# A change to a kernel

A Trainium2 kernel in raw Bass. Each change is traced through the code before it is run; then its result is given, and at the end why.

## The inputs

From the reference program:

~~~python
kernel_name = 'mk_dlrm_tower_d1_rec_r8_09a21f'
~~~

The reference program's inputs, by name, type and shape:

~~~text
dense_ctx: float32 [1024, 16]
ids: int32 [1024, 32]
tbl_0: float32 [1000, 64]
tbl_1: float32 [1000, 64]
tbl_2: float32 [12500, 64]
tbl_3: float32 [1250, 64]
tbl_4: float32 [125000, 64]
tbl_5: float32 [125000, 64]
tbl_6: float32 [1000, 64]
tbl_7: float32 [1250, 64]
tbl_8: float32 [125000, 64]
tbl_9: float32 [1000, 64]
tbl_10: float32 [12500, 64]
tbl_11: float32 [12500, 64]
tbl_12: float32 [1000, 64]
tbl_13: float32 [1250, 64]
tbl_14: float32 [1250, 64]
tbl_15: float32 [1250, 64]
tbl_16: float32 [12500, 64]
tbl_17: float32 [12500, 64]
tbl_18: float32 [1250, 64]
tbl_19: float32 [1000, 64]
tbl_20: float32 [1250, 64]
tbl_21: float32 [12500, 64]
tbl_22: float32 [12500, 64]
tbl_23: float32 [1000, 64]
tbl_24: float32 [1250, 64]
tbl_25: float32 [1250, 64]
tbl_26: float32 [12500, 64]
tbl_27: float32 [1000, 64]
tbl_28: float32 [1000, 64]
tbl_29: float32 [1000, 64]
tbl_30: float32 [1000, 64]
tbl_31: float32 [1000, 64]
W_top1: float32 [512, 512]
b_top1: float32 [512]
W_top2: float32 [512, 256]
b_top2: float32 [256]
W_top3: float32 [256, 1]
L0_rec_W: float32 [496, 64, 64]
~~~

## The kernel

This version passes the check below. Parts that the changes do not touch are left out, as marked.

~~~python
from contextlib import ExitStack
import numpy as np
import concourse.bass as bass
from concourse import mybir
ALU = mybir.AluOpType
ACT = mybir.ActivationFunctionType
AX = mybir.AxisListType
F32 = mybir.dt.float32
P = 128
B = 1024
F = 32
D = 64
FP = F // 2
BANK = 512
QB = 256
QUARTERS = B // QB
QT = QB // P
TILES = B // P
NPAIR = F * (F - 1) // 2
NCTX = 16
CHUNKS = 4
SUMS = 64
H1, H2 = 512, 256
MLP_SUMS = H1 // P + H2 // P + 1
# ... lines 25 to 39 stand in the diff
    return first_pair(i) + j - i - 1
def w_base(m):
    return sum(F - 2 * a for a in range(m))
W_COLUMNS = w_base(FP)
def row_chunks(m):
    return [] if m > 10 else {3: [12, 8], 2: [12, 7], 1: [12, 8], 0: [12, 7]}.get(m, [12])
# ... lines 46 to 63 stand in the diff
                else:
                    columns.append(("columns", q, (single, (m, ks[-1]))))
# ... lines 66 to 84 stand in the diff
                    m = x[2] + 2 * g + 1 - r
                    index[z_row(2 * a + g // 2) + r, g % 2] = pair(2 * m, 2 * m + 1)
            continue
        for half, (m, k) in enumerate(x[2]):
            for odd in (0, 1):
                for j in (0, 1):
                    index[z_row(2 * a + odd) + j, half] = pair(2 * m + odd, 2 * k + j)
    of = np.zeros(2 * P, np.int32)
    for n, (m, c) in enumerate(ROW_UNITS):
        for odd in (0, 1):
            for j in range(8):
                of[16 * n + 8 * odd + j] = pair(2 * m + odd, 2 * c + j)
# ... lines 97 to 175 stand in the diff
    with ctx:
        def sb(name, shape, dt=F32):
            return ctx.enter_context(nc.sbuf_tensor(name, shape, dt))
        def sem(name):
            return ctx.enter_context(nc.semaphore(name))
        ids_sb = sb("ids_sb", [P, TILES, F], mybir.dt.int32)
        w1_index_sb = sb("w1_index_sb", [P, CHUNKS], mybir.dt.int32)
        rows = sb("rows", [P, 2 * QT, F * D])
        w_sb = sb("w_sb", [P, W_COLUMNS, D])
        X = sb("X", [P, 2 * FP, QB])
        column_products = sb("column_products", [P, COLUMN_PRODS, 2, BANK])
        row_products = sb("row_products", [P, ROW_PRODS, 2, BANK])
        ident = sb("ident", [P, P])
        ones_window = sb("ones_window", [P, 62])
        z_nat = sb("z_nat", [P, 2 * QT, 2 * P])
        z = sb("z", [P, CHUNKS, QB])
        h1 = sb("h1", [P, H1 // P, QB])
        h2 = sb("h2", [P, H2 // P, QB])
        y = sb("y", [1, QB])
        w1_sb = sb("w1_sb", [P, CHUNKS, H1])
        w2_sb = sb("w2_sb", [P, H1 // P, H2])
        w3_sb = sb("w3_sb", [P, H2 // P])
        b1_sb = sb("b1_sb", [P, H1 // P])
        b2_sb = sb("b2_sb", [P, H2 // P])
        left = ctx.enter_context(nc.psum_tensor("left", [P, RING, 2, BANK], F32))
        turned = ctx.enter_context(nc.psum_tensor("turned", [P, BANK], F32))
        z_sum = ctx.enter_context(nc.psum_tensor("z_sum", [P, BANK], F32))
        ids_loaded = sem("ids_loaded")
        index_loaded = sem("index_loaded")
        context_loaded = [sem(f"context_loaded{b}") for b in (0, 1)]
# ... lines 206 to 212 stand in the diff
        transposed = sem("transposed")
        copied = sem("copied")
        projected = sem("projected")
        multiplied = sem("multiplied")
        dve_summed = sem("dve_summed")
        act_summed = sem("act_summed")
        summed = sem("summed")
        z_copied = sem("z_copied")
        layer_summed = sem("layer_summed")
        layer_copied = sem("layer_copied")
        y_stored = sem("y_stored")
        slot, freed = {}, []
        turn, turn_freed = {}, []
        copies = {}
        for what, n in plan:
            if what == "work":
                slot[what, n] = len(freed)
                freed.append((multiplied, n + 1))
            elif what in ("x", "zT", "wT"):
                turn[what, n] = len(turn_freed)
                copies[what, n] = len(copies) + 1
                turn_freed.append((copied, len(copies)))
            elif what == "early":
                for piece in (0, 1):
                    slot[what, piece] = len(freed)
                    freed.append((layer_copied, MLP_SUMS * n + 2 * piece + 2))
            elif what == "layer1" and n[0] < QUARTERS - 1 and n[1] % 2 == 0 or what == "layer2" and n[1] == 0 or what == "layer3":
                turn[what, n] = len(turn_freed)
                turn_freed.append((layer_copied, MLP_SUMS * n[0] + {"layer1": n[1] + 2, "layer2": 6, "layer3": 7}[what]))
        def claim(eng, n):
            if n >= RING:
                eng.wait_ge(*freed[n - RING])
            return n % RING
# ... lines 246 to 269 stand in the diff
        def least_field(x):
            return min(m for m, k in x[2]) if x[0] == "columns" else x[3] if x[0] == "rows" else x[2]
        block = ctx.enter_context(nc.Block())
        @block.sync
        def _(sp):
            sp.dma_start(ids_sb[:, :, :], ids.rearrange("(t p) f -> p t f", p=P)).then_inc(ids_loaded, 16)
            for m in range(FP - 1, -1, -1):
                for i in (2 * m, 2 * m + 1):
                    if i < F - 1:
                        a, pairs, odd = first_pair(i), F - 1 - i, i % 2
                        column = w_base(m) + 1 + odd
                        sp.dma_start(w_sb[D * odd:D * odd + D, column:column + pairs, :],
                                     W[a:a + pairs].rearrange("p d e -> d p e")).then_inc(w_loaded[m], 16)
                if m == FP // 2:
                    sp.dma_start(w1_index_sb[:, :], w1_index).then_inc(index_loaded, 16)
            context = dense_ctx.rearrange("(q t p) f -> q p t f", p=P, t=QT)
            for q in (0, 1):
                sp.dma_start(z_nat[:, QT * q:QT * (q + 1), 2 * P - NCTX:], context[q]).then_inc(context_loaded[q], 16)
            sp.dma_start(w2_sb[:, :, :], W2.rearrange("(c p) n -> p c n", p=P)).then_inc(mlp_loaded, 16)
            with nc.allow_non_contiguous_dma(reason="a few hundred words"):
                sp.dma_start(w3_sb[:, :], W3.rearrange("(c p) n -> p (c n)", p=P)).then_inc(mlp_loaded, 16)
                sp.dma_start(b1_sb[:, :], b1.rearrange("(c p) -> p c", p=P)).then_inc(mlp_loaded, 16)
                sp.dma_start(b2_sb[:, :], b2.rearrange("(c p) -> p c", p=P)).then_inc(mlp_loaded, 16)
            for q in range(QUARTERS):
                sp.wait_ge(layer_copied, MLP_SUMS * (q + 1))
                sp.dma_start(out[q * QB:(q + 1) * QB, :].rearrange("b o -> o b"), y[:, :]).then_inc(y_stored, 16)
                if q + 2 < QUARTERS:
                    sp.dma_start(z_nat[:, q % 2 * QT:(q % 2 + 1) * QT, 2 * P - NCTX:],
                                 context[q + 2]).then_inc(context_loaded[q % 2], 16)
            sp.wait_ge(y_stored, 16 * QUARTERS)
        @block.gpsimd
        def _(pool):
            nc.gpsimd.memset(ident[:, :], 0.0).then_inc(ident_zeroed, 1)
            pool.wait_ge(ident_zeroed, 1)
            nc.gpsimd.affine_select(out=ident[:, :], in_=ident[:, :], compare_op=ALU.not_equal, fill=1.0, base=0,
                                    pattern=[[-1, P]], channel_multiplier=1).then_inc(ident_ready, 1)
            pool.wait_ge(ids_loaded, 16)
            for q in range(QUARTERS):
                if q >= 2:
                    pool.wait_ge(multiplied, work_of_quarter[q - 2])
                if q == 1:
                    pool.wait_ge(index_loaded, 16)
                    for c in range(CHUNKS):
                        pool.indirect_dma_start(
# ... lines 314 to 326 stand in the diff
            dve.wait_ge(window_ready, 1)
            nc.vector.memset(ones_window[0:D, 30:31], 1.0).then_inc(window_ready, 1)
            nc.vector.memset(ones_window[D:P, 31:32], 1.0).then_inc(window_ready, 1)
            def multiply(w):
                dve.wait_ge(projected, w + 1)
                x, s = work[w], slot["work", w] % RING
                q = x[1]
                if x[0] != "rows":
                    a = columns_before[w]
                    to, of = column_products[:, a % COLUMN_PRODS, :, :], left[:, s, :, :]
                    if a >= COLUMN_PRODS:
                        dve.wait_ge(summed, 2 * (a - COLUMN_PRODS + 1))
                    if x[0] == "own":
                        for r in (0, 1):
                            part, n = slice(D * r, D * r + D), q % 2 * FP + x[2] + 1 - r
                            ins = nc.vector.tensor_tensor(to[part].rearrange("p o (g b) -> p (o g) b", b=QB),
                                                          of[part].rearrange("p o (g b) -> p (o g) b", b=QB),
                                                          X[part, n:n + 7:2, :], ALU.mult)
                        ins.then_inc(multiplied, 1)
                        return
                    (m, k), (m2, k2) = x[2]
                    n = q % 2 * FP + k
                    if k == k2:
                        nc.vector.tensor_tensor(to.rearrange("p o (g b) -> p (o g) b", b=QB),
                                                of.rearrange("p o (g b) -> p (o g) b", b=QB),
                                                X[:, n:n + 1, :].to_broadcast([P, 4, QB]), ALU.mult).then_inc(multiplied, 1)
                    else:
                        nc.vector.tensor_tensor(to, of, X[:, n:n + 2, :].rearrange("p g b -> p (g b)").unsqueeze(1).to_broadcast(
                            [P, 2, BANK]), ALU.mult).then_inc(multiplied, 1)
                    return
                n = rows_before[w]
                if n >= ROW_PRODS:
                    wait_row_sums(dve, n - ROW_PRODS + 1)
                t, c = x[2] % (2 * QT), x[4]
                nc.vector.tensor_tensor(row_products[:, n % ROW_PRODS, :, :], left[:, s, :, :],
                                        rows[:, t:t + 1, 2 * D * c:2 * D * (c + 4)].to_broadcast([P, 2, BANK]),
                                        ALU.mult).then_inc(multiplied, 1)
            def row_sum(w):
                x, n = work[w], rows_before[w]
                dve.wait_ge(multiplied, w + 1)
                z_nat_free(dve, x[1])
                column = 16 * ROW_UNITS.index(x[3:5])
                nc.vector.tensor_reduce(z_nat[:, x[2] % (2 * QT), column:column + 16],
                                        row_products[:, n % ROW_PRODS, :, :].rearrange("p o (j d) -> p (o j) d", d=D),
                                        AX.X, ALU.add).then_inc(dve_summed, 1)
            for what, n in plan:
                if what == "work":
                    multiply(n)
                elif what == "rowsum":
                    row_sum(n)
# ... lines 377 to 390 stand in the diff
                    ins = nc.scalar.activation(w_sb[D:P, w_base(m) + 1, :], turned[0:D, D * i:D * (i + 1)], ACT.Copy)
                ins.then_inc(copied, 1)
            def row_sum(w, o):
                x, n = work[w], rows_before[w]
                act.wait_ge(multiplied, w + 1)
                z_nat_free(act, x[1])
                for j in range(8):
                    tile, column = x[2] % (2 * QT), 16 * ROW_UNITS.index(x[3:5]) + 8 * o + j
                    product = row_products[:, n % ROW_PRODS, o, j * D:(j + 1) * D]
                    ins = nc.scalar.activation(product, product, ACT.Copy, accum_out=z_nat[:, tile, column:column + 1])
                if o:
                    ins.then_inc(act_summed, 1)
            def z_free(q):
                if q:
                    act.wait_ge(layer_summed, MLP_SUMS * (q - 1) + H1 // P)
            def copy_z_sum(q):
                act.wait_ge(summed, SUMS * (q + 1))
                z_free(q)
                nc.scalar.activation(z[:, 0:2, :], z_sum[:, :].rearrange("p (c b) -> p c b", b=QB),
                                     ACT.Copy).then_inc(z_copied, 1)
            def copy_zT(q):
                act.wait_ge(transposed, copies["zT", q])
                z_free(q)
                nc.scalar.activation(z[:, 2:4, :], turned[:, :].rearrange("p (c b) -> p c b", b=QB),
                                     ACT.Copy).then_inc(copied, 1)
            def relu(what, q, n):
                act.wait_ge(mlp_loaded, 64)
                if what == "layer1":
                    bank = left[:, slot["early", n // 2] % RING, n % 2, 0:QB] if q == QUARTERS - 1 else turned[:, n % 2 * QB:n % 2 * QB + QB]
                    to, bias, sums = h1, b1_sb, n + 1
                else:
                    bank, to, bias, sums = turned[:, n * QB:n * QB + QB], h2, b2_sb, H1 // P + n + 1
                if what == "layer2" or q < QUARTERS - 1:
                    sums += 1 - n % 2
                act.wait_ge(layer_summed, MLP_SUMS * q + sums)
                nc.scalar.activation(to[:, n, :], bank, ACT.Relu, bias=bias[:, n:n + 1]).then_inc(layer_copied, 1)
            for what, n in plan:
                if what == "x":
                    copy_x(n)
                elif what == "wT":
                    copy_wT(n)
                elif what in ("rowsum0", "rowsum1"):
                    row_sum(n, what == "rowsum1")
                elif what == "sum" and n % SUMS == SUMS - 1:
                    copy_z_sum(n // SUMS)
                elif what == "zT":
                    copy_zT(n)
                elif what in ("layer1", "layer2") and n[1] % 2:
                    relu(what, n[0], n[1] - 1)
                    relu(what, *n)
                elif what == "layer3":
                    act.wait_ge(layer_summed, MLP_SUMS * (n[0] + 1))
                    if n[0]:
                        act.wait_ge(y_stored, 16 * n[0])
                    nc.scalar.activation(y[:, :], turned[0:1, 0:QB], ACT.Copy).then_inc(layer_copied, 1)
# ... lines 446 to 461 stand in the diff
            def transpose_w(n):
                claim_turned(pe, turn["wT", n])
                for i, m in enumerate(range(15 - 8 * n, 7 - 8 * n, -2)):
                    pe.wait_ge(w_loaded[m], 32 if m < FP - 1 else 16)
                    ins = nc.tensor.transpose(turned[0:D, D * i:D * (i + 1)], w_sb[0:D, w_base(m) + 1, :], ident[0:D, 0:D])
# ... lines 467 to 473 stand in the diff
                        column = QB * c + P * t
                        ins = nc.tensor.transpose(turned[:, column:column + P], z_nat[:, q % 2 * QT + t, P * c:P * c + P], ident[:, :])
                ins.then_inc(transposed, 1)
            def weights(odd, m, k, n):
                column = w_base(m) + 2 * (k - m)
                return w_sb[D * odd:D * odd + D, column:column + n, :].rearrange("p a e -> p (a e)")
# ... lines 480 to 489 stand in the diff
                if x[0] == "columns":
                    for g, (m, k) in enumerate(x[2]):
                        for odd in (0, 1):
                            ins = nc.tensor.matmul(left[:, s, odd, QB * g:QB * (g + 1)], weights(odd, m, k, 2),
                                                   X[D * odd:D * odd + D, q % 2 * FP + m, :], start=True, stop=True)
                elif x[0] == "rows":
                    t, m, c = x[2] % QT, x[3], x[4]
                    for odd in (0, 1):
                        ins = nc.tensor.matmul(left[:, s, odd, :], X[D * odd:D * odd + D, q % 2 * FP + m, P * t:P * (t + 1)],
                                               weights(odd, m, c, 8), start=True, stop=True)
                else:
                    pe.wait_ge(copied, copies["wT", 1 - x[2] // 8])
                    for g in range(4):
                        for o in (0, 1):
                            m, part, to = x[2] + 2 * g + o, slice(D * o, D * o + D), slice(D - D * o, P - D * o)
                            ins = nc.tensor.matmul(left[to, s, g // 2, g % 2 * QB:(g % 2 + 1) * QB], w_sb[part, w_base(m) + 1, :],
                                                   X[part, q % 2 * FP + m, :], start=True, stop=True)
                ins.then_inc(projected, 1)
            def reduce(v):
                w = column_work[v // 2]
                if v == 0:
                    pe.wait_ge(window_ready, 3)
                pe.wait_ge(multiplied, w + 1)
                if v % SUMS == 0 and v:
                    pe.wait_ge(z_copied, v // SUMS)
                r, t = v % 4, v % SUMS // 4
                nc.tensor.matmul(z_sum[32 * r:32 * r + 32, :], ones_window[:, 30 - 2 * t:62 - 2 * t],
                                 column_products[:, v // 2 % COLUMN_PRODS, v % 2, :],
                                 start=(t == 0), stop=(t == SUMS // 4 - 1)).then_inc(summed, 1)
            def layer1(q, n, chunks, begins, ends):
                pe.wait_ge(w1_loaded, 16 * CHUNKS)
                if 2 in chunks:
                    pe.wait_ge(copied, copies["zT", q])
                if 0 in chunks:
                    pe.wait_ge(z_copied, q + 1)
                if q == QUARTERS - 1:
                    use = slot["early", n // 2]
                    bank = left[:, claim(pe, use) if begins and n % 2 == 0 else use % RING, n % 2, 0:QB]
                else:
                    if n % 2 == 0:
                        claim_turned(pe, turn["layer1", (q, n)])
                    bank = turned[:, n % 2 * QB:n % 2 * QB + QB]
                for c in chunks:
                    ins = nc.tensor.matmul(bank, w1_sb[:, c, n * P:(n + 1) * P], z[:, c, :],
                                           start=(begins and c == chunks[0]), stop=(ends and c == chunks[-1]))
                if ends:
                    ins.then_inc(layer_summed, 1)
            def layer2(q, n):
                pe.wait_ge(mlp_loaded, 64)
                if n == 0:
                    claim_turned(pe, turn["layer2", (q, n)])
                for c in range(H1 // P):
                    if n == 0:
                        pe.wait_ge(layer_copied, MLP_SUMS * q + c + 1)
                    ins = nc.tensor.matmul(turned[:, n * QB:(n + 1) * QB], w2_sb[:, c, n * P:(n + 1) * P], h1[:, c, :],
                                           start=(c == 0), stop=(c == H1 // P - 1))
                ins.then_inc(layer_summed, 1)
            def layer3(q):
                claim_turned(pe, turn["layer3", (q, 0)])
                for c in range(H2 // P):
                    pe.wait_ge(layer_copied, MLP_SUMS * q + H1 // P + c + 1)
                    ins = nc.tensor.matmul(turned[0:1, 0:QB], w3_sb[:, c:c + 1], h2[:, c, :],
                                           start=(c == 0), stop=(c == H2 // P - 1))
                ins.then_inc(layer_summed, 1)
            column_work = [w for w, x in enumerate(work) if x[0] != "rows"]
            for what, n in plan:
                if what == "x":
                    transpose_x(n)
                elif what == "work":
                    project(n)
                elif what == "sum":
                    reduce(n)
                elif what == "zT":
                    transpose_z(n)
                elif what == "wT":
                    transpose_w(n)
                elif what == "early":
                    for i in range(H1 // P):
                        layer1(n, i, [2, 3], True, False)
                elif what == "layer1":
                    layer1(*n, *(([0, 1], False, True) if n[0] == QUARTERS - 1 else ([2, 3, 0, 1], True, True)))
                elif what == "layer2":
                    layer2(*n)
                elif what == "layer3":
                    layer3(n[0])
def kernel(**inputs):
# ... lines 576 to 579 left out
    def given(name, a):
        a = np.ascontiguousarray(a)
        arrays[f"in_{name}_dram"] = a
        return nc.dram_tensor(f"in_{name}_dram", a.shape, mybir.dt.from_np(a.dtype), kind="ExternalInput").ap()
    tables = [given(f"tbl_{f}", inputs[f"tbl_{f}"]) for f in range(F)]
    args = [given(n, inputs[n]) for n in ("L0_rec_W", "W_top1", "b_top1", "W_top2", "b_top2", "W_top3")]
    ctx_and_ids = [given(n, inputs[n]) for n in ("dense_ctx", "ids")]
    index = given("w1_rows", w1_rows())
    out = nc.dram_tensor("out_0_dram", (B, 1), F32, kind="ExternalOutput").ap()
    dlrm_tower(nc, *ctx_and_ids, tables, *args, index, out)
    r = _run(nc, [arrays], core_ids=[0])
    return r.results[0]["out_0_dram"]
~~~

## The check

Each version is built for the chip and then run in the instruction-level simulator with its race detector on. The run must end, and the outputs must be finite and agree with the reference within bounds. A version can fail by a data race, a semaphore race, a deadlock, NaN or inf, wrong values, a read of memory that it has not written, or a refusal by the build. The simulator fills memory that was never written with NaN and refuses most reads of bytes that still belong to an earlier tile.

## Change 1, to the kernel above

~~~diff
--- before.py
+++ after.py
@@ -25,15 +25,15 @@
 RING = 3
 LAG = 2
 TURN = 8
-COLUMN_PRODS = 7
-ROW_PRODS = 4
-FIRST_BATCHES = [4, 2] + [1] * 10
-SECOND_BATCHES = [4, 2, 2, 2, 2, 2, 2]
-X_AHEAD = 6
-X_APART = 4
-MLP_AT = [("zT", 5), (("layer1", 0), 10), (("layer1", 1), 11), (("layer1", 2), 17), (("layer1", 3), 18),
-          (("layer2", 0), 25), (("layer2", 1), 26), (("layer3", 0), 32)]
-EARLY = range(10, 3, -1)
+COLUMN_PRODS = 6
+ROW_PRODS = 5
+BATCHES = [2, 2, 2, 1, 1, 1, 1, 2, 2, 2]
+MLP_STAGES = [("zT", 0), ("layer1", 0), ("layer1", 1), ("layer1", 2), ("layer1", 3), ("layer2", 0), ("layer2", 1), ("layer3", 0)]
+MLP_APART = 3
+WORK, OWN, SUM, SET, TRANSPOSE, LAYER, SWITCH, RELOAD = 0.87, 1.85, 0.215, 0.15, 0.12, 1.72, 0.1, 0.12
+MULTIPLY, ROWSUM_DVE, ROWSUM_ACT, COPY, RELU, SIGNAL = 1.23, 1.23, 3.9, 0.6, 0.47, 0.12
+GATHER, LANDING, W_FIRST, W_PAIR = 5.0, 9.5, 6.0, 0.1
+ACT_SLACK, DVE_SLACK, MARGIN, NEAR, LAST_LEAD = 0.5, 0.6, 1.0, 0.3, 0.15
 def first_pair(i):
     return sum(F - 1 - a for a in range(i))
 def pair(i, j):
@@ -46,18 +46,14 @@
 def column_groups(m):
     return [k for k in range(m + 1, FP) if not any(c <= k < c + 4 for c in row_chunks(m))]
 ROW_UNITS = [(m, c) for m in range(FP - 1, -1, -1) for c in row_chunks(m)]
-def merged(a, b):
-    placed = [((i + 0.5) / len(c), x) for c in (a, b) for i, x in enumerate(c)]
-    return [x for _, x in sorted(placed, key=lambda p: p[0])]
 def make_work():
-    work = [("rows", 0, 0, m, c) for m in EARLY for c in row_chunks(m)]
-    begin = {}
+    columns, rows = [], []
     for q in range(QUARTERS):
         single = None
         for m in range(FP - 1, -1, -1):
-            begin[q, m] = len(work)
             ks = column_groups(m)
-            columns = []
+            if m % 8 == 0:
+                columns.append(("own", q, m))
             if len(ks) % 2:
                 if single is None:
                     single = (m, ks[-1])
@@ -66,19 +62,15 @@
                     single = None
                 ks = ks[:-1]
             columns += [("columns", q, ((m, k), (m, k + 1))) for k in reversed(ks[::2])]
-            rows = [("rows", q, QT * q + t, m, c) for c in row_chunks(m) for t in range(QT)]
-            rows = [x for x in rows if x not in work[:len(EARLY)]]
-            if m % 8 == 0:
-                columns.insert(0, ("own", q, m))
-            work += rows + columns if (q, m) == (QUARTERS - 1, 0) else merged(rows, columns)
-    return work, begin
-def column_slots():
-    return [w for w in make_work()[0] if w[1] == 0 and w[0] != "rows"]
+            rows += [("rows", q, QT * q + t, m, c) for c in row_chunks(m) for t in range(QT)]
+    return columns, rows
+COLUMN_PIECES = len(make_work()[0]) // QUARTERS
+ROW_PIECES = len(make_work()[1]) // QUARTERS
 def z_row(v):
     return 32 * (v % 4) + 2 * (v % SUMS // 4)
 def w1_rows():
     index = np.zeros((P, CHUNKS), np.int32)
-    for a, x in enumerate(column_slots()):
+    for a, x in enumerate(make_work()[0][:COLUMN_PIECES]):
         if x[0] == "own":
             for g in range(4):
                 for r in (0, 1):
@@ -97,79 +89,212 @@
     of[2 * P - NCTX:] = NPAIR + np.arange(NCTX)
     index[:, 2:] = of.reshape(2, P).T
     return index
-def summed_by_dve(n, rows_in_all):
-    return n % 3 == 0 or n >= rows_in_all - 2
+def make_batches():
+    batches = []
+    for q in range(QUARTERS):
+        m = FP
+        for n in BATCHES if q == 0 else [2] * (FP // 2):
+            batches.append((q, list(range(m - 1, m - 1 - n, -1))))
+            m -= n
+    return batches
+class Order:
+    def __init__(self):
+        self.columns, self.rows = make_work()
+        self.batches = make_batches()
+        self.plan, self.work = [], []
+        self.pe = self.dve = self.act = self.bank = 0.0
+        self.fill = None
+        self.end = []
+        self.left = [0.0] * RING
+        self.column_work, self.row_work, self.waiting = [], [], []
+        self.row_end, self.sum_end, self.z_end = {}, {}, {}
+        self.sums = self.batch = 0
+        self.x_ready = {}
+        self.mlp, self.stage, self.mlp_ready, self.mlp_work = 0, 0, 0.0, -99
+        self.w_ready, t = {}, W_FIRST
+        for m in range(FP - 1, -1, -1):
+            t += (2 * (F - 1 - 2 * m) - 1) * W_PAIR
+            self.w_ready[m] = t
+    def done(self, q):
+        return len(self.column_work) >= COLUMN_PIECES * (q + 1) and len(self.row_work) >= ROW_PIECES * (q + 1)
+    def landed(self, q, m):
+        if q < 2:
+            return GATHER * (FP * q + FP - m) + LANDING
+        if not self.done(q - 2):
+            return None
+        begin = max(GATHER * FP * q, max(e for e, x in zip(self.end, self.work) if x[1] == q - 2))
+        return max(begin + GATHER * (FP - m), GATHER * (FP * q + FP - m)) + LANDING
+    def on_pe(self, what, begin, length):
+        late = begin > self.pe + 0.01
+        self.pe = max(begin, self.pe) + (SWITCH if what != self.fill else RELOAD if late else 0) + length
+        self.fill = what
+    def on_act(self, length):
+        self.act = max(self.act, self.pe + SIGNAL) + length
+        return self.act
+    def by_act(self, n):
+        self.act = max(self.act, self.end[self.row_work[n]] + SIGNAL) + ROWSUM_ACT
+        self.row_end[n] = self.act
+        self.plan += [("rowsum0", self.row_work[n]), ("rowsum1", self.row_work[n])]
+    def by_dve(self, n):
+        self.dve = max(self.dve, self.end[self.row_work[n]] + SIGNAL) + ROWSUM_DVE
+        self.row_end[n] = self.dve
+        self.plan.append(("rowsum", self.row_work[n]))
+    def sum_rows(self, now, limit):
+        while self.waiting:
+            ready = self.end[self.row_work[self.waiting[0]]] + SIGNAL
+            if max(self.act, ready) <= now + ACT_SLACK:
+                self.by_act(self.waiting.pop(0))
+            elif max(self.dve, ready) + ROWSUM_DVE <= limit + DVE_SLACK:
+                self.by_dve(self.waiting.pop(0))
+            else:
+                return
+    def force_rows(self):
+        n = self.waiting.pop(0)
+        ready = self.end[self.row_work[n]] + SIGNAL
+        (self.by_dve if max(self.dve, ready) + ROWSUM_DVE <= max(self.act, ready) + ROWSUM_ACT else self.by_act)(n)
+    def x_candidate(self):
+        if self.batch < len(self.batches):
+            q, fields = self.batches[self.batch]
+            rows = self.landed(q, fields[-1])
+            if rows is not None:
+                return max(rows, self.bank) + SIGNAL
+        return None
+    def sum_candidate(self):
+        a = self.sums // 2
+        if a + TURN // 2 > len(self.column_work) or self.end[self.column_work[a + TURN // 2 - 1]] + SIGNAL > self.pe + NEAR:
+            return None
+        q = self.sums // SUMS
+        return max(self.pe, self.z_end[q - 1] + SIGNAL) if self.sums % SUMS == 0 and q else self.pe
+    def mlp_candidate(self):
+        q = self.mlp
+        if q == QUARTERS or q == QUARTERS - 1 and self.stage:
+            return None
+        what, n = MLP_STAGES[self.stage]
+        if what == "zT":
+            rows = ROW_PIECES * (q + 1)
+            if len(self.row_work) < rows or any(r < rows for r in self.waiting):
+                return None
+            ready = max(self.row_end[r] for r in range(rows))
+        elif (what, n) == ("layer1", 0):
+            if q not in self.z_end:
+                return None
+            ready = max(self.z_end[q], self.mlp_ready)
+        else:
+            ready = self.mlp_ready
+        if n % 2 == 0:
+            if len(self.work) - self.mlp_work < MLP_APART:
+                return None
+            ready = max(ready, self.bank)
+        return max(ready + SIGNAL + NEAR, self.pe)
+    def column_candidate(self):
+        n = len(self.column_work)
+        if n == len(self.columns) or n >= COLUMN_PRODS and 2 * (n - COLUMN_PRODS) + 1 not in self.sum_end:
+            return None
+        kind, q, of = self.columns[n]
+        ms = [m for m, k in of] if kind == "columns" else range(of, of + 8)
+        if (q, min(ms)) not in self.x_ready:
+            return None
+        ready = max(self.x_ready[q, min(ms)], self.left[len(self.work) % RING]) + SIGNAL
+        return max([self.pe, ready] + [self.w_ready[m] for m in ms])
+    def row_candidate(self):
+        n = len(self.row_work)
+        if n == len(self.rows):
+            return None
+        q, m = self.rows[n][1], self.rows[n][3]
+        if (q, m) not in self.x_ready or q > len(self.column_work) // COLUMN_PIECES + 1 or q - 2 >= self.mlp and self.stage == 0:
+            return None
+        ready = max(self.x_ready[q, m], self.left[len(self.work) % RING]) + SIGNAL
+        if n >= ROW_PRODS:
+            if n - ROW_PRODS not in self.row_end:
+                return None
+            ready = max(ready, self.row_end[n - ROW_PRODS] - WORK)
+        return max(self.pe, ready, self.w_ready[m])
+    def take_x(self, begin):
+        q, fields = self.batches[self.batch]
+        self.on_pe("x", begin, SET + 2 * len(fields) * TRANSPOSE)
+        self.plan.append(("x", self.batch))
+        self.bank = self.on_act(COPY)
+        for m in fields:
+            self.x_ready[q, m] = self.bank
+        self.batch += 1
+    def take_sum(self, begin):
+        self.on_pe("sum", begin, TURN * SUM)
+        for v in range(self.sums, self.sums + TURN):
+            self.plan.append(("sum", v))
+            self.sum_end[v] = self.pe
+        self.sums += TURN
+        if self.sums % SUMS == 0:
+            self.z_end[self.sums // SUMS - 1] = self.on_act(COPY)
+    def take_mlp(self, begin):
+        what, n = MLP_STAGES[self.stage]
+        self.on_pe("x", begin, {"zT": SET + 4 * TRANSPOSE, "layer3": LAYER / 2}.get(what, LAYER))
+        self.plan.append((what, self.mlp if what == "zT" else (self.mlp, n)))
+        if what in ("zT", "layer3") or n % 2:
+            self.bank = self.mlp_ready = self.on_act(COPY if what in ("zT", "layer3") else 2 * RELU)
+            self.mlp_work = len(self.work)
+        else:
+            self.mlp_ready = self.pe
+        self.stage += 1
+        if self.stage == len(MLP_STAGES):
+            self.mlp, self.stage = self.mlp + 1, 0
+    def take_work(self, x, begin):
+        length = OWN if x[0] == "own" else WORK
+        self.on_pe(x[0] == "own", begin, length)
+        self.sum_rows(max(begin, self.pe - length), self.pe + SIGNAL)
+        w, n = len(self.work), len(self.row_work)
+        begin = max(self.dve, self.pe + SIGNAL)
+        if x[0] == "rows" and n >= ROW_PRODS:
+            begin = max(begin, self.row_end[n - ROW_PRODS])
+        self.dve = begin + (2 if x[0] == "own" else 1) * MULTIPLY
+        self.work.append(x)
+        self.end.append(self.dve)
+        self.left[w % RING] = self.dve
+        self.plan.append(("work", w))
+        if x[0] == "rows":
+            self.waiting.append(n)
+            self.row_work.append(w)
+        else:
+            self.column_work.append(w)
+    def next(self):
+        found = {"x": self.x_candidate(), "sum": self.sum_candidate(), "mlp": self.mlp_candidate(),
+                 "row": self.row_candidate(), "column": self.column_candidate()}
+        found = {what: begin for what, begin in found.items() if begin is not None}
+        if not found:
+            if self.waiting:
+                self.force_rows()
+                return True
+            return False
+        delay = {what: begin + (MARGIN if what == "x" else 0) for what, begin in found.items()}
+        soon = max(self.pe + NEAR / 2, min(delay.values()) + NEAR / 6)
+        found = {what: begin for what, begin in found.items() if delay[what] <= soon}
+        if "x" in found:
+            self.take_x(found["x"])
+        elif "sum" in found:
+            self.take_sum(found["sum"])
+        elif "mlp" in found:
+            self.take_mlp(found["mlp"])
+        else:
+            ahead = len(self.row_work) / ROW_PIECES - len(self.column_work) / COLUMN_PIECES
+            lead = LAST_LEAD if len(self.row_work) >= ROW_PIECES * (QUARTERS - 1) else 0
+            if "row" in found and ("column" not in found or ahead <= lead):
+                self.take_work(self.rows[len(self.row_work)], found["row"])
+            else:
+                self.take_work(self.columns[len(self.column_work)], found["column"])
+        return True
 def make_plan():
-    work, begin = make_work()
-    batches, need = [], []
-    for t, sizes in ((0, FIRST_BATCHES), (1, SECOND_BATCHES)):
-        m = FP
-        for n in sizes:
-            fields = list(range(m - 1, m - 1 - n, -1))
-            batches.append((0, fields, [t]))
-            need.append(begin[0, fields[0]] if t else next((w for w, x in enumerate(work) if x[3] in fields), 0)
-                        if fields[0] in EARLY or fields[-1] in EARLY else 0 if fields[0] > 10 else len(EARLY))
-            m -= n
-    for q in range(1, QUARTERS):
-        for m in range(FP - 1, 0, -2):
-            batches.append((q, [m, m - 1], [0, 1]))
-            need.append(begin[q, m])
-    at, later = {}, len(work) + X_APART
-    for n in range(len(batches) - 1, -1, -1):
-        q, fields, ts = batches[n]
-        w = need[n]
-        if q or 1 in ts:
-            w = max(min(w - (X_AHEAD if q else 2), later - (X_APART if q else 1)), 0)
-            w = max(w, len(EARLY) - 1) if not q else w
-        later = w
-        at.setdefault(w, []).insert(0, n)
-    slots = [w for w, x in enumerate(work) if x[0] != "rows"]
-    row_work = [w for w, x in enumerate(work) if x[0] == "rows"]
-    stages = {}
-    for q in range(1, QUARTERS):
-        for what, n in MLP_AT:
-            stages[begin[q, FP - 1] + n] = (what, q - 1) if what == "zT" else (what[0], (q - 1, what[1]))
-    own = [w for w, x in enumerate(work) if x[0] == "own"]
-    plan, sums, waiting = [], 0, []
-    def row_sums(most):
-        while len(waiting) > most:
-            plan.append(("rowsum", waiting.pop(0)))
-    def sum_up_to(n):
-        nonlocal sums
-        while sums < n:
-            plan.append(("sum", sums))
-            sums += 1
-    for w, x in enumerate(work):
-        if w in (own[0] - 3, own[1] - 3):
-            plan.append(("wT", 0 if w == own[0] - 3 else 1))
-        plan += [("x", n) for n in at.get(w, [])]
-        if w in stages:
-            if stages[w][0] == "zT":
-                row_sums(0)
-            plan.append(stages[w])
-        if w in at or w in stages:
-            row_sums(max(len(waiting) - 1, 0))
-        if w in row_work and row_work.index(w) >= ROW_PRODS:
-            row_sums(sum(v > row_work[row_work.index(w) - ROW_PRODS] for v in waiting))
-        plan.append(("work", w))
-        for back, half in ((1, 0), (2, 1)):
-            if w - back in row_work:
-                n = row_work.index(w - back)
-                if not summed_by_dve(n, len(row_work)):
-                    plan.append((f"rowsum{half}", w - back))
-                elif half == 0:
-                    waiting.append(w - back)
-        row_sums(1)
-        ready = 2 * sum(s <= w - LAG for s in slots)
-        if ready - sums >= TURN:
-            sum_up_to(sums + TURN)
-            row_sums(0)
-    row_sums(0)
-    plan += [("zT", QUARTERS - 1), ("early", QUARTERS - 1)]
-    sum_up_to(2 * len(slots))
-    last = QUARTERS - 1
+    order = Order()
+    while order.next():
+        pass
+    plan, last = order.plan, QUARTERS - 1
+    if ("zT", last) not in plan:
+        plan.append(("zT", last))
+    plan.append(("early", last))
+    plan += [("sum", v) for v in range(order.sums, SUMS * QUARTERS)]
     plan += [("layer1", (last, n)) for n in range(4)] + [("layer2", (last, n)) for n in range(2)] + [("layer3", (last, 0))]
-    return plan, work, batches
+    own = [w for w, x in enumerate(order.work) if x[0] == "own"][:2]
+    for n, w in enumerate(own):
+        plan.insert(plan.index(("work", w - 3)), ("wT", n))
+    return plan, order.work, order.batches
 def dlrm_tower(nc, dense_ctx, ids, tables, W, W1, b1, W2, b2, W3, w1_index, out):
     plan, work, batches = make_plan()
     ctx = ExitStack()
@@ -206,7 +331,7 @@
         w1_loaded = sem("w1_loaded")
         mlp_loaded = sem("mlp_loaded")
         w_loaded = [sem(f"w_loaded{m}") for m in range(FP)]
-        rows_gathered = [[sem(f"rows_gathered{t}_{m}") for m in range(FP)] for t in range(2 * QT)]
+        rows_gathered = [[sem(f"rows_gathered{b}_{m}") for m in range(FP)] for b in (0, 1)]
         ident_zeroed = sem("ident_zeroed")
         ident_ready = sem("ident_ready")
         window_ready = sem("window_ready")
@@ -246,24 +371,22 @@
         def claim_turned(eng, n):
             if n:
                 eng.wait_ge(*turn_freed[n - 1])
-        x_ready = {(q, m): copies["x", n] for n, (q, fields, ts) in enumerate(batches) for m in fields}
-        first_ready = {m: copies["x", n] for n, (q, fields, ts) in enumerate(batches) if ts == [0] for m in fields}
+        x_ready = {(q, m): copies["x", n] for n, (q, fields) in enumerate(batches) for m in fields}
         columns_before, rows_before = [], []
         for x in work:
             n = len(columns_before)
             columns_before.append(sum(a[0] != "rows" for a in work[:n]))
             rows_before.append(sum(a[0] == "rows" for a in work[:n]))
-        rows_in_all = sum(x[0] == "rows" for x in work)
+        row_work = [w for w, x in enumerate(work) if x[0] == "rows"]
+        dve_sums = [n for what, n in plan if what == "rowsum"]
+        act_sums = [n for what, n in plan if what == "rowsum1"]
         work_of_quarter = [sum(x[1] <= q for x in work) for q in range(QUARTERS)]
-        ROWS_IN_QUARTER = len(ROW_UNITS) * QT
-        def on_dve(n):
-            return summed_by_dve(n, rows_in_all)
         def wait_row_sums(eng, n):
-            by_dve = sum(on_dve(i) for i in range(n))
-            if by_dve:
-                eng.wait_ge(dve_summed, by_dve)
-            if n - by_dve:
-                eng.wait_ge(act_summed, n - by_dve)
+            last = row_work[n - 1]
+            for by, pieces in ((dve_summed, dve_sums), (act_summed, act_sums)):
+                done = sum(w <= last for w in pieces)
+                if done:
+                    eng.wait_ge(by, done)
         def z_nat_free(eng, q):
             if q >= 2:
                 eng.wait_ge(transposed, copies["zT", q - 2])
@@ -314,13 +437,13 @@
                             out=w1_sb[:, c, :], out_offset=None, in_=W1,
                             in_offset=bass.IndirectOffsetOnAxis(ap=w1_index_sb[:, c:c + 1], axis=0),
                         ).then_inc(w1_loaded, 16)
-                pairs = [(m, t) for m in range(FP - 1, -1, -1) for t in range(QT)]
-                for m, t in sorted(pairs, key=lambda a: a[1]) if q == 0 else pairs:
-                    for f in (2 * m, 2 * m + 1):
-                        pool.indirect_dma_start(
-                            out=rows[:, q % 2 * QT + t, f * D:(f + 1) * D], out_offset=None, in_=tables[f],
-                            in_offset=bass.IndirectOffsetOnAxis(ap=ids_sb[:, QT * q + t, f:f + 1], axis=0),
-                        ).then_inc(rows_gathered[q % 2 * QT + t][m], 16)
+                for m in range(FP - 1, -1, -1):
+                    for t in range(QT):
+                        for f in (2 * m, 2 * m + 1):
+                            pool.indirect_dma_start(
+                                out=rows[:, q % 2 * QT + t, f * D:(f + 1) * D], out_offset=None, in_=tables[f],
+                                in_offset=bass.IndirectOffsetOnAxis(ap=ids_sb[:, QT * q + t, f:f + 1], axis=0),
+                            ).then_inc(rows_gathered[q % 2][m], 16)
         @block.vector
         def _(dve):
             nc.vector.memset(ones_window[:, :], 0.0).then_inc(window_ready, 1)
@@ -377,14 +500,13 @@
         @block.scalar
         def _(act):
             def copy_x(n):
-                q, fields, ts = batches[n]
+                q, fields = batches[n]
                 act.wait_ge(transposed, copies["x", n])
                 if q >= 2:
                     act.wait_ge(multiplied, work_of_quarter[q - 2])
-                a, b, wide = q % 2 * FP + fields[-1], q % 2 * FP + fields[0] + 1, P * len(ts)
-                nc.scalar.activation(X[:, a:b, P * ts[0]:P * ts[0] + wide],
-                                     turned[:, 0:wide * (b - a)].rearrange("p (k b) -> p k b", b=wide),
-                                     ACT.Copy).then_inc(copied, 1)
+                a, b = q % 2 * FP + fields[-1], q % 2 * FP + fields[0] + 1
+                ins = nc.scalar.activation(X[:, a:b, :], turned[:, 0:QB * (b - a)].rearrange("p (k b) -> p k b", b=QB), ACT.Copy)
+                ins.then_inc(copied, 1)
             def copy_wT(n):
                 act.wait_ge(transposed, copies["wT", n])
                 for i, m in enumerate(range(15 - 8 * n, 7 - 8 * n, -2)):
@@ -446,16 +568,15 @@
         @block.tensor
         def _(pe):
             def transpose_x(n):
-                q, fields, ts = batches[n]
+                q, fields = batches[n]
                 if n == 0:
                     pe.wait_ge(ident_ready, 1)
                 for m in fields:
-                    for t in ts:
-                        pe.wait_ge(rows_gathered[q % 2 * QT + t][m], 16 * 2 * (q // 2 + 1))
+                    pe.wait_ge(rows_gathered[q % 2][m], 16 * 2 * QT * (q // 2 + 1))
                 claim_turned(pe, turn["x", n])
                 for m in fields:
-                    for t in ts:
-                        column = P * len(ts) * (m - fields[-1]) + P * (t - ts[0])
+                    for t in range(QT):
+                        column = QB * (m - fields[-1]) + P * t
                         ins = nc.tensor.transpose(turned[:, column:column + P],
                                                   rows[:, q % 2 * QT + t, 2 * D * m:2 * D * (m + 1)], ident[:, :])
                 ins.then_inc(transposed, 1)
@@ -467,7 +588,7 @@
                 ins.then_inc(transposed, 1)
             def transpose_z(q):
                 pe.wait_ge(context_loaded[q % 2], 16 * (q // 2 + 1))
-                wait_row_sums(pe, ROWS_IN_QUARTER * (q + 1))
+                wait_row_sums(pe, ROW_PIECES * (q + 1))
                 claim_turned(pe, turn["zT", q])
                 for c in (0, 1):
                     for t in range(QT):
@@ -480,10 +601,7 @@
             def project(w):
                 x = work[w]
                 q, s = x[1], claim(pe, slot["work", w])
-                if x[0] == "rows" and x[2] == 0:
-                    pe.wait_ge(copied, first_ready[x[3]])
-                else:
-                    pe.wait_ge(copied, x_ready[q, least_field(x)])
+                pe.wait_ge(copied, x_ready[q, least_field(x)])
                 if q == 0:
                     for m in [m for m, k in x[2]] if x[0] == "columns" else [x[3]] if x[0] == "rows" else range(x[2], x[2] + 8):
                         pe.wait_ge(w_loaded[m], 32 if m < FP - 1 else 16)
~~~

### Trace

1. Hunks in order.
   - Constants: COLUMN_PRODS 7→6, ROW_PRODS 4→5, BATCHES, and model times.
   - make_work returns separate column and row lists; w1_rows takes the first COLUMN_PIECES columns.
   - class Order builds plan and work greedily from modelled times. make_plan appends the tail and inserts the two wT entries.
   - rows_gathered goes from 4x16 to 2x16 semaphores.
   - x_ready has one entry per (quarter, field); first_ready goes.
   - wait_row_sums counts from plan lists.
   - The gather loop, copy_x, transpose_x and project follow the whole-quarter batches.

2. Space and shapes. column_products and row_products hold 7+4=11 slots before and 6+5=11 after, each 2*512*4 = 4096 bytes, so SBUF use is unchanged. BATCHES sums to 2+2+2+1+1+1+1+2+2+2 = 16 = FP. A batch of two fields fills 2*256 = 512 columns of `turned`, exactly one 2 KiB bank. copy_x writes X[:, a:b, :] with b-a of 1 or 2, and its view of `turned` has the same shape.

3. Gather semaphores. Each (half, m) receives QT*2 = 4 DMAs of 16, which is 64 per quarter. The wait is `16 * 2 * QT * (q // 2 + 1)`: 64 for q=0 and 1, 128 for q=2 and 3. Several DMAs share one semaphore, but the wait takes the full sum. Quarter q+2's DMAs are issued only after works of quarter q were multiplied, which come after those waits. No partial count is used.

4. Piece counts. Row chunks: m=0..3 have two each, m=4..10 one each, so 15 units, and times QT is 30 rows a quarter. NPAIR is 496. Each chunk handles 4 field pairs, and `ROW_UNITS` takes 16 columns each: 15*16 = 240, plus NCTX 16 = 256 z_nat columns. SUMS=64 per quarter is 32 column pieces. `single` restarts each quarter, so slot v%64 means the same pairs in every quarter and w1_rows fits.

5. Row sums. `waiting` is first in, first out, so dve_sums and act_sums are both increasing. In wait_row_sums(n), last = row_work[n-1], and the number of entries <= last is what must have completed on each engine. A row multiply n >= 5 is taken only if `n - ROW_PRODS` is in row_end, so its sum stands earlier in the plan. For n=5 row 0 is summed first; the same test guards n=119. DVE never waits for its own later entry.

6. Column ring. Column n >= 6 needs sum 2*(n-6)+1 in sum_end, and DVE waits `summed` >= 2*(a-6+1). For n=6 sum 1 is planned and the wait is 2. At the end, leftover sums follow all work and need only multiplied, so they close.

7. z_nat reuse. A row of quarter 2 needs zT(0) planned: `q - 2 >= self.mlp and self.stage == 0` refuses it otherwise. Its sums wait for transposed >= copies["zT", 0], which is earlier in the plan. The context reload follows layer_copied 7*(q+1).

8. wT entries. own pieces of quarter 0 are m=8, then m=0. project waits copies["wT", 0] and then copies["wT", 1]. Each entry is inserted before work w-3 and numbered afterwards, since slots and copies are counted from the finished plan. Quarter 0 has no MLP pair that it could split.

9. work_of_quarter counts works with quarter <= q, while `multiplied` counts in plan order. Can the orders differ? The two lists may interleave at a boundary. At (30 rows, 31 columns) `ahead` is 0.03 and a column is taken; at (29, 32) it is negative and a row is taken. So balanced picks cross exactly at work 62. At the 0/1 boundary the model lands quarter 1's fields 13,12 at 5*(16+4)+9.5 = 109.5, after quarter 0's estimated end near 101. The 1/2 boundary is closer: a row blocked by its ring there would let a column of quarter 2 pass the last row of quarter 1. The gathers of quarter 3 could then be unordered with that row's multiply. The hazard is open, since the exact plan cannot be stepped to that work by hand.

10. For X the same count is weaker but helped. x(q) is placed after done(q-2) plus at least 14.5 modelled microseconds. PE meanwhile claims `left` slots with freed[n-3], so later projections wait on the last multiplies. transposed then carries that order to copy_x; TensorE matmuls complete in program order according to the Trainium skill's TensorE page.

11. `turned` sharing. layer1 n=0 and n=1 share one claim, freed at layer_copied 7q+2. Both relus sit at n=1, and relu n=0 waits for both sums. An x planned between the two would make PE wait for a relu needing its own later matmul, which is a deadlock. Is it excluded? x_candidate has no stage test. The odd stage is available at pe+0.42, and x carries MARGIN 1.0, so only an x falling due within roughly 2 to 3 of the 10 units between batches splits a pair.

12. Quarter 0's MLP by hand. x batches of quarter 1 begin near 99.6, 109.6, 119.6 and 129.6. MLP_APART wants three works after zT, and those exist only after fields 13,12: about 111.3 to 114. layer1 0 and 1 then take about 114.4 to 118.3, before the x at 119.6. The next three works follow that x, with layer1 2 and 3 near 126 to 130 against an x delay of 130.6. The pairs fit between batches, the second narrowly. Quarters 1 and 2 have more backlog and no such lock; a split remains possible but is not shown.

13. ACT order. copy_z_sum(q) waits layer_summed 7(q-1)+4, which is met if layer1 of q-1 is planned before sum 64q+63. About 60 works separate the quarters, and the MLP needs groups of three, so it fits. The same spacing lets quarter 2's MLP finish before work runs out; otherwise MLP_APART would strand it.

14. Weighing. Every fixed wait and count agrees. Two schedule-dependent hazards remain: an x splitting a layer pair (deadlock, met first) and a row passing its quarter boundary (race). The boundary rule and the margin steer away from both, and the part traced by hand avoids them. The riskiest new access is quarter 3's gather into `rows`, held by `pool.wait_ge(multiplied, work_of_quarter[q - 2])` if the `ahead` rule keeps the boundary. A pass is narrowly the likelier result, with deadlock next.

Verdict before the run: it passes the check (chance of passing: 58 in 100).

### Result

The version failed with a data race.

~~~text
RaceCondition: Single-core race (core 0)
WRITE(rows) without proper synchronization with prior op READ(rows) which is DVE instruction #75, but this WRITE is only synchronized with DVE instructions through #72. The current op is SDMA packets on SWDGE queue 0 (qPoolDynamic) engines 0,1,2,3,4,5,6,7,8,9,10,11,12,13,14,15 (#152 on engine 0).
Prior Instruction I-1116 : DVE TensorTensor wait:S[act_summed]>=19 out=[dt.float32@row_products_set+3072:[[5120, 128], [1, 1024]]] in=[dt.float32@left_set+1024:[[3072, 128], [1, 1024]], dt.float32@rows_set+896:[[8192, 128], [0, 2], [1, 512]]] op=AluOpType.mult  update:S[multiplied]++1
Current Instruction I-570 :  PL DMACopy out=[dt.float32@rows_set+1280:[[8192, 128], [1, 64]]] in=[dt.float32@in_tbl_20_dram_set:[[64, 1250], [1, 64]], dt.int32@ids_sb_set+148:[[256, 128], [1, 1]], R[Pool_last_index_568]] queue=qPoolDynamic mode=Copy oob_is_err=True cce_op=AluOpType.bypass single_packet=False ant_dge_precooked=False  update:S[rows_gathered0_10]+=16
~~~

## Trying a fix

Step 9 found this, but it strikes boundary 0/1: the gather (`ids_sb` offset 148: tile 4, field 20) is quarter 2's; the read at 896 with `act_summed` 19 fits only quarter 0's row 28. `work_of_quarter` must give the last work's position, which also covers the same wait in `copy_x`.

~~~diff
--- before.py
+++ after.py
@@ -381,5 +381,5 @@
         dve_sums = [n for what, n in plan if what == "rowsum"]
         act_sums = [n for what, n in plan if what == "rowsum1"]
-        work_of_quarter = [sum(x[1] <= q for x in work) for q in range(QUARTERS)]
+        work_of_quarter = [max(w for w, x in enumerate(work) if x[1] == q) + 1 for q in range(QUARTERS)]
         def wait_row_sums(eng, n):
             last = row_work[n - 1]
~~~

`multiplied` rises in plan order, so waiting for the last position of quarter q-2 covers each of its reads, however the lists interleave. `landed` already places x(q) after `done(q - 2)`, so the later threshold needs nothing that waits on the gather. The schedule and all allocations stay as they were. The remaining risk is an x batch falling between two layers that share `turned`, which would deadlock later in the run than this race. Chance of passing: 77 in 100.

The patched version deadlocked.

~~~text
DeadlockException: Deadlock detected!
simulate(): machine quiescent with 41 timeline(s) still parked — deadlock:
  core 0 I-1227: parked on SemWait { wait: SyncWait { sync_type: semaphore, id: 159, ant_name: Some("projected"), wait_mode: sem_ge_imm, wait_value: Some(92), wait_reg: None }, receive_overhead_ns: 11 }
  core 0 I-2421: parked on SemWait { wait: SyncWait { sync_type: semaphore, id: 157, ant_name: Some("transposed"), wait_mode: sem_ge_imm, wait_value: Some(21), wait_reg: None }, receive_overhead_ns: 8 }
  core 0 I-2423: parked on DeviceAcquire { device: Engine { engine: Activation, component: WAIT_STAGE }, role: OTHER, parts: DeviceParts { mask: 65535, mode: 0 } }
  core 0 I-4458: parked on DeviceAcquire { device: Engine { engine: PE, component: WAIT_STAGE }, role: OTHER, parts: DeviceParts { mask: 65535, mode: 0 } }
[cut]
~~~

### A second try, on top of the first

The first fault is gone; the deadlock it hid now shows, the one step 11 describes. DVE waits for `projected` 92, ACT for `transposed` 21. The twelve copies of quarter 0, eight x batches of quarter 1 and zT(0) make 21, so ACT likely stands in `copy_x` of quarter 1's last batch. PE's own wait is cut. With x between an even layer and its odd one, PE's `claim_turned` for x waits for `layer_copied`, which only the two relus at the odd entry raise. Those relus stand behind that `copy_x` and also need PE's later matmul. `x_candidate` has no stage test, and a backlogged x is taken before mlp. The repair must keep every pair sharing one claim unbroken; refusing x at an odd stage does so for `layer1` and `layer2` in all quarters, whatever the modelled times.

~~~diff
--- before.py
+++ after.py
@@ -154,5 +154,5 @@
         (self.by_dve if max(self.dve, ready) + ROWSUM_DVE <= max(self.act, ready) + ROWSUM_ACT else self.by_act)(n)
     def x_candidate(self):
-        if self.batch < len(self.batches):
+        if self.batch < len(self.batches) and MLP_STAGES[self.stage][1] % 2 == 0:
             q, fields = self.batches[self.batch]
             rows = self.landed(q, fields[-1])
~~~

Only x can claim `turned` inside an open pair, and the test now refuses it there. An odd stage always has a candidate, since it needs neither `MLP_APART` nor the bank, so x cannot be refused forever; `stage` stays below the length of `MLP_STAGES`. Counts and space are unchanged. The plan shifts slightly, so a late MLP could leave `copy_z_sum` without its layers, or the cut PE wait could prove to be another one; both look less likely than a pass. Chance of passing: 77 in 100.

The patched version passed the check.

The runs agree with both causes: after each patched line the fault then showing was gone. It does not prove PE's cut wait or that ACT stood in quarter 1's last batch; the patched version was not run on a chip. This cures both and gives up an x placed inside a pair. Another place to watch: `q - 2 >= self.mlp and self.stage == 0` does not refuse a row of quarter 3 while quarter 0's MLP is at a nonzero stage, though that row's sum waits for zT(1). No run shown met that.

## Why change 1 failed

The rule for `rows`: a threshold on `multiplied` must reach at least the position of the quarter's last reader in the plan; its number of pieces need not. Before the change `make_work` built the quarters one after another, so the two were equal. The rule for `turned`: no other claim may stand between two layers that share one. A chip has no other order between the gather and the read; the Trainium skill's DMA page leaves it to semaphores. Corruption is possible there, not run.

The trace in hindsight. Step 9 had the mechanism, then dismissed it at boundary 0/1. It took quarter 0's end as "near 101" without deriving it, and assumed that a row is always available at (29, 32). The code says `if "row" in found and ("column" not in found or ahead <= lead)`: a row held by `row_end[n - ROW_PRODS]` drops out and a column goes ahead.

Printed numbers speak against 101. Fields 3 and 2 land at 5*14 + 9.5 = 79.5 and open rows 14 to 21; fields 1 and 0 land at 5*16 + 9.5 = 89.5 and open rows 22 to 29. Row 28 waits for the sums of rows 0 to 23, so ten sums (rows 14 to 23) lie between 79.5 and it. If eight of them run on ACT at `ROWSUM_ACT` 3.9, they take 31.2 and end no earlier than 110.7, past the 109.5 at which quarter 1's fields 13 and 12 land. Step 9 expected boundary 1/2 and quarter 3's gather; it was 0/1 and quarter 2's. Step 3 was false where it said that quarter q+2's DMAs are issued only after works of quarter q were multiplied: the wait covered the first 62 works in plan order, and row 28 was not among them.

Step 4's "4 field pairs" per chunk holds only for (m, k) blocks; in pairs as `NPAIR` counts them a chunk has 16.

Step 11 described the deadlock that the second run most likely met, but trusted `MARGIN`. That margin is added to the time at which an x falls due, so an x already overdue can still be chosen ahead of the odd stage. Step 12's estimate, built on the same "near 101", saw the pairs fit. Step 14 expected the deadlock to be met first; the race was. It was also false in saying that the boundary rule steers away from the race and that the part traced by hand avoids it. In the patched version the order is a test in `x_candidate`, not a matter of modelled times.

To carry over. When a scheduler begins to interleave groups that were contiguous, check each semaphore threshold formed by counting a group's members: it must reach at least the position of the last member in issue order. Where two steps share one buffer claim and the next claim waits for both, forbid other claims between them by a test, not by a timing margin.
